# A change to a kernel

A Trainium2 kernel in raw Bass. Each change is traced through the code before it is run; then its result is given, and at the end why.

## The inputs

The reference program's inputs, by name, type and shape:

~~~text
L0_attn_x: float32 [8, 512, 128]
L0_attn_Wq: float32 [128, 128]
L0_attn_bq: float32 [128]
L0_attn_Wk: float32 [128, 128]
L0_attn_bk: float32 [128]
L0_attn_Wv: float32 [128, 128]
L0_attn_bv: float32 [128]
L0_attn_gamma: float32 [128]
L0_attn_beta: float32 [128]
L0_ffn_ln_scale: float32 [128]
L0_ffn_ln_bias: float32 [128]
L0_ffn_attn_w: float32 [128, 128]
L0_ffn_attn_b: float32 [128]
L0_ffn_gate_w: float32 [8, 128]
L0_ffn_w1: float32 [8, 128, 512]
L0_ffn_b1: float32 [8, 512]
L0_ffn_w2: float32 [8, 512, 128]
L0_ffn_b2: float32 [8, 128]
L0_ffn_next_w: float32 [128, 128]
L0_ffn_next_b: float32 [128]
~~~

## The kernel

This version passes the check below. Parts that the changes do not touch are left out, as marked.

~~~python
from contextlib import ExitStack
import concourse.bass as bass
from concourse import mybir
F32 = mybir.dt.float32
BF16 = mybir.dt.bfloat16
I32 = mybir.dt.int32
ALU = mybir.AluOpType
ACT = mybir.ActivationFunctionType
AX = mybir.AxisListType
P = 128
B, T, C = 8, 512, 128
HEADS, DH = 16, 8
E, HID = 8, 512
MB = 2
NT = B * T // P
TB = T // P
STEPS = B // MB
MT = NT // MB
LOADS = ((0, 2 * TB), (2 * TB, 2 * TB), (4 * TB, NT - 4 * TB))
GROUPS = ((0, 4 * TB), (4 * TB, 2 * TB), (6 * TB, 2 * TB))
FIRST = {t0 // TB: k for k, (t0, n) in enumerate(GROUPS)}
EC = T // 2
HC = HID // P
G = 4
NG = HEADS // G
PARTS = 3
VW = DH + 1
SPLIT = PARTS * PARTS * DH
MROW = SPLIT
LIVE = MROW + 1 + PARTS
BLOCK = 3
BAR_ROWS = 48
STACK = LIVE + BAR_ROWS
assert BAR_ROWS * BLOCK >= P and STACK <= P
QROWS = PARTS * DH + 1 + PARTS
BAR_KEYS = (0.0, 2.0 ** -37, 2.0 ** 13, 2.0 ** 63)
BAR_QUERIES = (-2.0 ** 62, -2.0 ** 12, -2.0 ** -38)
STORES = (PARTS + 1, 2 * PARTS - 1)
# ... lines 39 to 44 stand in the diff
TOP12 = -4096
class Tokens:
    def __init__(self, eng):
        self.eng, self.counts = eng, {}
    def next(self, sem, n=1):
        key = id(sem)
        count = self.counts.get(key, (sem, 0))[1] + n
        self.counts[key] = (sem, count)
        return count
    def settle(self):
        for sem, count in self.counts.values():
            self.eng.sem_inc(sem, -count)
        self.counts = {}
def rsqrt_newton(link, dve, y, t, a, steps):
    link(dve.tensor_scalar(t.bitcast(I32), a.bitcast(I32), 1, None, ALU.logical_shift_right))
    link(dve.tensor_scalar(y.bitcast(I32), t.bitcast(I32), -1, RSQRT_SEED, ALU.mult, ALU.add))
    for _ in range(steps):
        link(dve.tensor_tensor(t, y, y, ALU.mult))
        link(dve.tensor_tensor(t, t, a, ALU.mult))
        link(dve.tensor_scalar(t, t, -0.5, 1.5, ALU.mult, ALU.add))
        link(dve.tensor_tensor(y, y, t, ALU.mult))
def row_sum(link, dve, total, s16, s8, s4, s2, src):
    add = dve.tensor_tensor
    link(dve.tensor_reduce(s16, src.rearrange("p n (k l) -> p n l k", l=16), AX.X, ALU.add))
    v = s16.rearrange("p n (a b l) -> p n a b l", a=2, b=2)
    link(add(s8, v[:, :, :, 0, :], v[:, :, :, 1, :], ALU.add))
    link(add(s4, s8[:, :, 0, :], s8[:, :, 1, :], ALU.add))
    v = s4.rearrange("p n (a b) -> p n a b", b=2)
    link(add(s2, v[:, :, :, 0], v[:, :, :, 1], ALU.add))
    link(add(total, s2[:, :, 0], s2[:, :, 1], ALU.add))
# ... lines 75 to 77 left out
def build_program(nc, ctx, x, wq, wk, wv, wattn, wnext, w1, w2, cols, rows, out):
    def sb(name, shape, dt=F32, where=ctx):
        return where.enter_context(nc.sbuf_tensor(name, shape, dt))
    def sem(name):
        return ctx.enter_context(nc.semaphore(name))
# ... lines 83 to 86 left out
    mask_dram = nc.dram_tensor("mask_scratch", (NT, P), BF16, kind="Internal").ap()
    x_all = sb("x_all", [P, NT, C])
    xn_all = sb("xn_all", [P, NT, C])
    gate_all = sb("gate_all", [P, NT, C])
    v_all = sb("v_all", [P, NT, HEADS * VW])
    zero_all = sb("zero_all", [P, NT])
    live_all = sb("live_all", [P, NT])
    ones_b = sb("ones_b", [PARTS, T], BF16)
    ident = sb("ident", [P, P])
    ident_b = sb("ident_b", [P, P], BF16)
    bar_q = sb("bar_q", [BAR_ROWS, T], BF16)
    bar_k = sb("bar_k", [BAR_ROWS, T], BF16)
# ... lines 99 to 104 stand in the diff
    w1_sb = w1_room[:, :].rearrange("p (e h) -> p e h", e=E)
    w2_sb = w2_room[:, :].rearrange("p (e j d) -> p e j d", e=E, j=HC)
    def stack_of(room):
        return room[:, :].bitcast(BF16).rearrange("p (g h t) -> p g h t", g=NG, h=G)
# ... lines 109 to 115 stand in the diff
        for r in range(PARTS):
            n = QROWS if r == PARTS - 1 else PARTS * DH
            src = q_dram[bass.ds(b, 1), 0:n, G * g:G * g + G, :].rearrange("b r h t -> (b r) (h t)")
            sp.dma_start(qx[par][PARTS * DH * r:PARTS * DH * r + n, g].rearrange("p h t -> p (h t)"),
                         src).then_inc(stack_in[par][g], 16)
    def load_keys(sp, b, par, g):
        for r in range(PARTS):
            src = k_dram[bass.ds(b, 1), r:r + PARTS, :, G * g:G * g + G, :].rearrange("b p d h t -> (b p d) (h t)")
            sp.dma_start(kx[par][PARTS * DH * r:PARTS * DH * (r + 1), g].rearrange("p h t -> p (h t)"),
                         src).then_inc(stack_in[par][g], 16)
    def load_mask(sp, b, par, g, done):
        src = mask_dram[bass.ds(b * TB, TB), :].rearrange("n t -> (n t)")
        sp.dma_start(kx[par][MROW:MROW + 1, g],
                     src.unsqueeze(0).unsqueeze(0).broadcast_to([1, G, T])).then_inc(done, 16)
    def load_fixed(sp, par, g):
        sp.dma_start(kx[par][MROW + 1:LIVE, g],
                     ones_b[:, :].unsqueeze(1).broadcast_to([PARTS, G, T])).then_inc(fixed_in[par][g], 16)
# ... lines 133 to 138 stand in the diff
        def s1(name, shape, dt=F32):
            return sb(name, shape, dt, one)
        wq_sb, wk_sb, wv_sb = s1("wq_sb", [P, C]), s1("wk_sb", [P, C]), s1("wv_sb", [P, C])
        wattn_sb, wnext_sb = s1("wattn_sb", [P, C]), s1("wnext_sb", [P, C])
        cols_sb = s1("cols_sb", [P, cols.shape[1]])
        bq, bk, ln_scale, ln_bias, attn_b = (cols_sb[:, k:k + 1] for k in range(5))
        b2 = [cols_sb[:, 5 + e:6 + e] for e in range(E)]
        b1 = [[cols_sb[:, 5 + E + HC * e + j:6 + E + HC * e + j] for j in range(HC)] for e in range(E)]
        ones_p = s1("ones_p", [P, P], BF16)
        bias_rest = s1("bias_rest", [P, 2, C])
        bias_part = s1("bias_part", [P, PARTS, 2, C], BF16)
        bias_rows = s1("bias_rows", [P, 2, C], BF16)
        s16, s8, s4 = s1("s16", [P, NT, 16]), s1("s8", [P, NT, 2, 4]), s1("s4", [P, NT, 4])
        s2 = s1("s2", [P, NT, 2])
        win = s1("win", [P, NT, 4])
        small = s1("small", [P, 16, NT])
        cen, work = xn_all, gate_all
        quo = s1("quo", [P, TB, C])
        qhi = s1("qhi", [P, TB, C])
        qlo = s1("qlo", [P, TB, C])
        xl_st = s1("xl_st", [P, 2, TB, C])
        shift = s1("shift", [P, NT])
        xnT = s1("xnT", [P, 2, T])
        xlT = s1("xlT", [P, T])
        xaT = s1("xaT", [P, T])
        hid = s1("hid", [P, 2, HC, EC])
        eoT = s1("eoT", [P, T])
# ... lines 166 to 174 stand in the diff
        w_in, w_ffn_in = sem("w_in"), sem("w_ffn_in")
        blank, consts = sem("blank"), sem("consts")
        bars_ready = sem("bars_ready")
        dve_self, act_self = sem("dve_self"), sem("act_self")
        xn_ready, sums_ready = sem("xn_ready"), sem("sums_ready")
# ... lines 180 to 184 left out
        xa_done, h_done, eo_done, next_done = sem("xa_done"), sem("h_done"), sem("eo_done"), sem("next_done")
# ... lines 186 to 193 left out
        mask_ready, maskT_done, maskT_ready, mask_out = (sem(n) for n in (
            "mask_ready", "maskT_done", "maskT_ready", "mask_out"))
        mean, var, a, v2, y, y2, t, t2, s, sh, sl, r, nr, rem, t3 = (small[:, k, :] for k in range(15))
# ... lines 197 to 206 left out
        with nc.Block() as block:
            @block.sync
            def _(sp):
                for k, (t0, n) in enumerate(LOADS):
# ... lines 211 to 221 left out
                tok = Tokens(sp)
                for i in range(B - 1):
# ... lines 224 to 226 left out
                    if i == 1:
                        sp.wait_ge(bars_ready, 1)
                        for g in range(NG):
                            load_fixed(sp, 0, g)
# ... lines 231 to 236 stand in the diff
                pool.memset(ident_b[:, :], 0.0).then_inc(blank, 1)
                pool.memset(ones_p[:, :], 1.0).then_inc(blank, 1)
                pool.memset(ones_b[:, :], 1.0).then_inc(blank, 1)
# ... lines 240 to 248 left out
                pool.sem_inc(consts, 2)
                chain = [0]
                def link(ins):
                    chain[0] += 1
                    ins.then_inc(pool_self, 1)
                    pool.wait_ge(pool_self, chain[0])
# ... lines 255 to 260 left out
                for p in range(PARTS):
                    on_p = slice(32 * p, 32 * p + 1)
                    link(pool.tensor_copy(bias_rows[on_p, :, :], bias_part[on_p, p]))
                pool.sem_inc(bias_ready, 1)
# ... lines 265 to 267 left out
                def bar_rows():
# ... lines 269 to 279 left out
                    pool.sem_inc(bars_ready, 1)
# ... lines 281 to 297 left out
                def first_roots(tok, group):
# ... lines 299 to 317 left out
                    link(tt(s_, s_, t_, ALU.add))
                def root_halves(group):
                    at = slice(group[0], group[0] + group[1])
                    halves(s[:, at], sh[:, at], sl[:, at], t[:, at], t3[:, at])
                    pool.sem_inc(roots_ready, 1)
                def totals(tok, i):
                    at = slice(TB * i, TB * i + TB)
                    pool.wait_ge(lanes_ready, tok.next(lanes_ready))
                    v = s16[:, at, :].rearrange("p n (a b l) -> p n a b l", a=2, b=2)
                    link(tt(s8[:, at, :, :], v[:, :, :, 0, :], v[:, :, :, 1, :], ALU.add))
                    link(tt(s4[:, at, :], s8[:, at, 0, :], s8[:, at, 1, :], ALU.add))
                    v = s4[:, at, :].rearrange("p n (a b) -> p n a b", b=2)
                    link(tt(s2[:, at, :], v[:, :, :, 0], v[:, :, :, 1], ALU.add))
                    link(tt(rem[:, at], s2[:, at, 0], s2[:, at, 1], ALU.add))
                    link(pool.tensor_scalar(shift[:, at], rem[:, at], -1.0 / C, None, ALU.mult))
                    link(tt(shift[:, at], shift[:, at], y2[:, at], ALU.mult))
                    pool.sem_inc(sums_ready, 1)
                tok = Tokens(pool)
                for i in range(B):
# ... lines 337 to 343 left out
                    if i == 5:
                        root_halves(GROUPS[2])
                    if i == 1:
# ... lines 347 to 360 stand in the diff
                chain = [0]
                def link(ins):
                    chain[0] += 1
                    ins.then_inc(dve_self, 1)
                    dve.wait_ge(dve_self, chain[0])
                tt = dve.tensor_tensor
                def means(group):
                    at = slice(group[0], group[0] + group[1])
# ... lines 369 to 371 left out
                def centred(group):
                    t0, n = group
                    at = slice(t0, t0 + n)
                    xg = x_all[:, at, :]
                    link(tt(cen[:, at, :], xg, mean[:, at].unsqueeze(2).broadcast_to([P, n, C]), ALU.subtract))
                def variances(group):
                    at = slice(group[0], group[0] + group[1])
                    link(tt(work[:, at, :], cen[:, at, :], cen[:, at, :], ALU.mult))
                    link(dve.tensor_reduce(win[:, at, :], work[:, at, :].rearrange("p n (w k) -> p n w k", k=32),
                                           AX.X, ALU.add))
                    link(tt(var[:, at], win[:, at, 0], win[:, at, 1], ALU.add))
                    link(tt(var[:, at], var[:, at], win[:, at, 2], ALU.add))
                    link(tt(var[:, at], var[:, at], win[:, at, 3], ALU.add))
                    link(dve.tensor_scalar(a[:, at], var[:, at], 1.0 / C, 1e-5, ALU.mult, ALU.add))
                    link(dve.tensor_scalar(v2[:, at], var[:, at], (1.0 + 1e-5) / C, 1e-5 * 1e-5, ALU.mult, ALU.add))
                def seeds(group):
                    at = slice(group[0], group[0] + group[1])
                    both, bits, first = small[:, 2:4, at], small[:, 6:8, at], small[:, 4:6, at]
                    link(dve.tensor_scalar(bits.bitcast(I32), both.bitcast(I32), 1, None, ALU.logical_shift_right))
                    link(dve.tensor_scalar(first.bitcast(I32), bits.bitcast(I32), -1, RSQRT_SEED, ALU.mult, ALU.add))
                    dve.sem_inc(seeds_ready, 1)
                def roots(group):
# ... lines 394 to 407 left out
                    link(dve.scalar_tensor_tensor(out=rem_, in0=t_, scalar=-2.0, in1=rem_, op0=ALU.mult, op1=ALU.add))
# ... lines 409 to 411 left out
                    link(dve.scalar_tensor_tensor(out=s_, in0=t_, scalar=0.5, in1=s_, op0=ALU.mult, op1=ALU.add))
# ... lines 413 to 416 left out
                    dve.sem_inc(root_done, 1)
                def inverses(tok, group):
                    at = slice(group[0], group[0] + group[1])
# ... lines 420 to 422 left out
                def quotients(i):
                    tiles = slice(TB * i, TB * i + TB)
# ... lines 425 to 428 left out
                    for in0, by, in1, op, dst in (
                            (qhi, sh, cu, ALU.subtract, wu), (qlo, sh, wu, ALU.add, wu),
                            (qhi, sl, wu, ALU.add, wu), (qlo, sl, wu, ALU.add, wu),
                            (wu, nr, quo, ALU.add, xn_all[:, tiles, :])):
# ... lines 433 to 436 left out
                        link(ins)
                    dve.sem_inc(xn_ready, 1)
                def sums(i):
# ... lines 440 to 450 stand in the diff
                    dve.wait_ge(rest_ready, i + 1)
                def lows(tok, i):
                    dve.wait_ge(mid_ready, tok.next(mid_ready))
# ... lines 454 to 461 left out
                tok = Tokens(dve)
# ... lines 463 to 471 left out
                for i in range(B):
# ... lines 473 to 483 left out
                        seeds(GROUPS[2])
                    if i > 0:
                        rests(tok, i - 1)
# ... lines 487 to 495 stand in the diff
                link(dve.tensor_scalar(half[:, :, :], rows_sb[:, 2:4, :], 0.5, None, ALU.mult))
            @block.scalar
            def _(act):
                act.wait_ge(w_in, 16 * 6)
                act.wait_ge(consts, 1)
                act.sem_inc(vb_free, 1)
                for s in range(2):
                    act.sem_inc(parts_out[s][0], 16 * STORES[0])
                    act.sem_inc(parts_out[s][1], 16 * STORES[1])
                def second_norm(tok, i):
                    act.wait_ge(sums_ready, tok.next(sums_ready))
# ... lines 507 to 511 left out
                def norm_out(tok, n):
                    act.wait_ge(trx_done, tok.next(trx_done))
                    act.activation(xnT[:, n % 2, :], banks[:, TRX, :], ACT.Copy).then_inc(xnT_ready, 1)
                def second_out(tok):
                    act.wait_ge(trl_done, tok.next(trl_done))
                    act.activation(xlT[:, :], banks[:, TRL, :], ACT.Identity, bias=ln_bias,
                                   scale=ln_scale).then_inc(xlT_ready, 1)
                def product_out(tok):
                    act.wait_ge(xa_done, tok.next(xa_done))
                    act.activation(xaT[:, :], banks[:, XB, :], ACT.Identity, bias=attn_b).then_inc(xaT_ready, 1)
                def gelu_out(tok, i):
                    act.wait_ge(next_done, tok.next(next_done))
                    act.activation(gate_all[:, TB * i:TB * i + TB, :].rearrange("p n c -> p (n c)"), banks[:, VB, :],
# ... lines 525 to 531 left out
                def split(tok, i, o):
# ... lines 533 to 536 left out
                    act.activation(full[:, o, :], banks[:, QB + o, :], ACT.Relu, bias=bias)
                    act.activation(parts[:, i % 2, o, 0, :], banks[:, QB + o, :], ACT.Relu,
                                   bias=bias).then_inc(split_ready, 1)
                def values_out(tok, i):
                    act.wait_ge(v_done, tok.next(v_done))
                    at = slice(TB * i, TB * i + TB)
                    act.activation(v_all[:, at, :].rearrange("p n (h w) -> p n h w", w=VW)[:, :, :, 0:DH],
                                   banks[:, VB, :].rearrange("p (n h d) -> p n h d", n=TB, d=DH),
                                   ACT.Relu).then_inc(vb_free, 1)
                tok = Tokens(act)
# ... lines 547 to 553 left out
                values_out(tok, 0)
                for i in range(B):
                    n, last = i % STEPS, i == B - 1
                    if i > 0:
# ... lines 558 to 566 stand in the diff
                        for j in range(HC):
                            if j % 2 == 0:
                                act.wait_ge(h_done, tok.next(h_done))
                            ins = act.activation(hid[:, h, j, :],
                                                 banks[:, bank + j // 2, EC * (j % 2):EC * (j % 2) + EC],
                                                 ACT.Gelu, bias=b1[2 * n + h][j])
                        ins.then_inc(hid_ready, 1)
                    if last:
                        mids(tok, i)
                    if not last:
                        second_norm(tok, i + 1)
                    act.wait_ge(eo_done, tok.next(eo_done))
                    for h in range(2):
                        ins = act.activation(eoT[:, EC * h:EC * h + EC], banks[:, XB, EC * h:EC * h + EC],
                                             ACT.Identity, bias=b2[2 * n + h])
                    ins.then_inc(eoT_ready, 1)
                    if not last:
# ... lines 584 to 587 left out
            def _(pe):
                mm = pe.matmul
                pe.wait_ge(w_in, 16 * 6)
                pe.wait_ge(consts, 2)
                def normed(tok, i):
                    pe.wait_ge(xn_ready, tok.next(xn_ready))
                    for k in range(TB):
                        ins = pe.transpose(banks[:, TRX, P * k:P * k + P], xn_all[:, TB * i + k, :], ident[:, :])
                    ins.then_inc(trx_done, 1)
                def second_normed(tok, i):
                    pe.wait_ge(xl_ready, tok.next(xl_ready))
                    for k in range(TB):
                        ins = pe.transpose(banks[:, TRL, P * k:P * k + P], xl_st[:, i % 2, k, :], ident[:, :])
                    ins.then_inc(trl_done, 1)
                def projections(tok, i):
                    xT = xnT[:, i % 2, :]
                    mm(banks[:, QB, :], wq_sb[:, :], xT, start=True, stop=True).then_inc(q_done, 1)
                    mm(banks[:, KB, :], wk_sb[:, :], xT, start=True, stop=True).then_inc(k_done, 1)
                    pe.wait_ge(vb_free, tok.next(vb_free))
                    bias_first(0)
                    for k in range(TB):
                        ins = mm(banks[:, VB, P * k:P * k + P], xT[:, P * k:P * k + P], wv_sb[:, :],
                                 start=False, stop=(k == TB - 1))
                    ins.then_inc(v_done, 1)
                def attn_product(tok, n):
                    pe.wait_ge(xlT_ready, tok.next(xlT_ready))
                    mm(banks[:, XB, :], wattn_sb[:, :], xlT[:, :], start=True, stop=False)
                    if n > 0:
                        pe.wait_ge(xnT_ready, tok.next(xnT_ready))
                    mm(banks[:, XB, :], ident[:, :], xnT[:, n % 2, :], start=False, stop=True).then_inc(xa_done, 1)
                def bias_first(row):
                    return mm(banks[:, VB, :], ones_p[:, :],
                              bias_rows[:, row:row + 1, :].broadcast_to([P, TB, C]), start=True, stop=False)
                def hold(n):
# ... lines 622 to 627 stand in the diff
                    for k in range(TB):
                        ins = mm(banks[:, VB, P * k:P * k + P], eoT[:, P * k:P * k + P], wnext_sb[:, :],
                                 start=False, stop=(k == TB - 1))
                    ins.then_inc(next_done, 1)
                tok = Tokens(pe)
                pe.wait_ge(bias_ready, 1)
                pe.wait_ge(root_done, 1)
                hold(HELD)
# ... lines 636 to 638 left out
                second_normed(tok, 0)
                attn_product(tok, 0)
                for i in range(B):
# ... lines 642 to 651 stand in the diff
                    for h in range(2):
                        bank = H0B if h == 0 else QB
                        if h == 1:
                            pe.wait_ge(vb_free, tok.next(vb_free))
                        for j in range(HC):
                            ins = mm(banks[:, bank + j // 2, EC * (j % 2):EC * (j % 2) + EC],
                                     w1_sb[:, 2 * n + h, P * j:P * j + P], xaT[:, EC * h:EC * h + EC],
# ... lines 659 to 670 stand in the diff
                        normed(tok, i + 1)
# ... lines 672 to 686 stand in the diff
            at = c * T
            for k, heads in parts_of:
                for h in heads:
                    KPLACE[k, h] = at
                    at += T - P * k
# ... lines 692 to 705 stand in the diff
        ots = s2b("ots", [P, T])
        rec = s2b("rec", [P, TB, G, 2])
        att = s2b("att", [P, TB, C])
        res = s2b("res", [P, TB, C])
        seed = s2b("seed", [P, 2, TB])
        newton = s2b("newton", [P, TB])
        mix = s2b("mix", [P, 2, TB, C])
        mixed = s2b("mixed", [P, TB, C])
        gate = s2b("gate", [P, TB, C])
        last_gate = s2b("last_gate", [P, TB, C])
        factors = s2b("factors", [P, 2, TB, C])
        stats = s2b("stats2", [P, TB, 6])
        aggr = s2b("aggr2", [P, TB, 2])
        bits = s2b("bits", [P, TB])
        mrow_in = [sem("mrow_in0"), sem("mrow_in1")]
        s_done, s_free = sem("s_done"), sem("s_free")
# ... lines 722 to 730 left out
        with nc.Block() as block:
            @block.sync
            def _(sp):
                def maxima(tok, par, g):
                    sp.wait_ge(mT_ready, tok.next(mT_ready))
                    sp.dma_start(qx[par][MROW + 1:LIVE, g].rearrange("p h (n t) -> p (h n) t", t=P),
                                 mT[:, g % 2, :]).then_inc(mrow_in[g % 2], 16)
# ... lines 738 to 741 left out
                def batch(tok, b):
                    par, last = b % 2, b == B - 1
# ... lines 744 to 747 left out
                    for g in range(NG):
# ... lines 749 to 752 left out
                        if not last:
# ... lines 754 to 756 left out
                            if b == 1:
                                store_keys(sp, B - 1, range(g, 2 * PARTS - 1, NG))
                        if g == 0 and b >= 2:
                            store(tok, b - 2)
                    if last:
# ... lines 762 to 770 left out
                tok = Tokens(sp)
# ... lines 772 to 774 left out
                maxima(tok, 0, 0)
# ... lines 776 to 778 left out
            def _(pool):
                tt = pool.tensor_tensor
                chain = [0]
                def link(ins):
                    chain[0] += 1
# ... lines 784 to 790 stand in the diff
                    link(tt(mneg[:, 1], mneg[:, 0], part[0], ALU.subtract))
                    link(pool.tensor_copy(part[1], mneg[:, 1]))
                    tt(part[2], mneg[:, 1], part[1], ALU.subtract).then_inc(mparts_ready, 1)
                def values_in(b, g):
                    pool.tensor_copy(vg[:, g, :, :, VW * (g % 2):VW * (g % 2 + 1)],
                                     v_all[:, b * TB:b * TB + TB, G * VW * g:G * VW * (g + 1)].rearrange(
                                         "p n (h w) -> p n h w", w=VW))
                def normalise(tok):
                    var, y = seed[:, 0], seed[:, 1]
                    pool.wait_ge(stats_ready, tok.next(stats_ready))
                    for _ in range(3):
                        link(tt(newton[:, :], y, y, ALU.mult))
                        link(tt(newton[:, :], newton[:, :], var, ALU.mult))
                        link(pool.tensor_scalar(newton[:, :], newton[:, :], -0.5, 1.5, ALU.mult, ALU.add))
# ... lines 805 to 807 left out
                    pool.sem_inc(res_free, 1)
                def gate_in(tok, b):
# ... lines 810 to 812 left out
                    link(tt(into[:, :, :], into[:, :, :], gel, ALU.add))
                def scaled():
                    link(tt(mix[:, 0], mix[:, 1], half[:, 0:1, :].broadcast_to([P, TB, C]), ALU.mult))
                    link(tt(mix[:, 1], mix[:, 0], half[:, 1:2, :].broadcast_to([P, TB, C]), ALU.add))
                def mix_out(b):
                    at = bass.ds(b * TB, TB)
                    link(tt(mix[:, 0], mix[:, 1], gate[:, :, :], ALU.mult))
                    pool.sem_inc(gate_free, 1)
                    if b > 0:
                        pool.wait_ge(out_stored, 16 * b)
                    tt(mixed[:, :, :], mix[:, 0], x_all[:, at, :], ALU.add).then_inc(out_ready, 1)
                def last_factors(tok, b):
                    at = bass.ds(b * TB, TB)
                    link(tt(factors[:, 1], last_gate[:, :, :], half[:, 1:2, :].broadcast_to([P, TB, C]), ALU.mult))
                    link(tt(factors[:, 1], factors[:, 1], x_all[:, at, :], ALU.add))
                    link(tt(factors[:, 0], last_gate[:, :, :], half[:, 0:1, :].broadcast_to([P, TB, C]), ALU.mult))
                    pool.sem_inc(factors_ready, 1)
                def batch(tok, b):
                    first, last = b == 0, b == B - 1
                    for g in range(NG):
                        if not (last and g >= NG - 2):
                            maxima(NG * b + g + 2)
                        if g == 0 and not first:
                            values_in(b, NG - 1)
                        if g > 0 and not last:
# ... lines 838 to 844 left out
                        if last and g == 2:
                            gate_in(tok, b)
                            last_factors(tok, b)
                        if g == 3 and not first:
                            mix_out(b - 1)
# ... lines 850 to 862 stand in the diff
            def _(dve):
                chain = [0]
                def link(ins):
                    chain[0] += 1
                    ins.then_inc(dve_self, 1)
                    dve.wait_ge(dve_self, chain[0])
                tt = dve.tensor_tensor
                slots = [0]
                def chunk(tok, u, c):
                    q, heads = SCHUNKS[c]
                    w = P * (q + 1)
                    dve.wait_ge(s_done, tok.next(s_done))
                    dve.tensor_reduce(mx[:, u % 2, heads[0]:heads[-1] + 1, q],
                                      banks[:, S0 + slots[0] % SLOTS, 0:w * len(heads)].rearrange(
                                          "p (h k) -> p h k", k=w), AX.X, ALU.max).then_inc(s_free, 1)
                    slots[0] += 1
                def attended(tok, pair):
                    dve.wait_ge(otr_done, tok.next(otr_done))
                    v = banks[:, S0 + slots[0] % SLOTS, :].rearrange("p (n j w) -> p n j w", n=TB, j=G)[
                        :, :, :, 0:VP].rearrange("p n j (u w) -> p n j u w", u=2)
                    link(dve.reciprocal(rec[:, :, :, :], v[:, :, :, :, DH]))
                    for u in range(2):
                        at = G * DH * (2 * pair + u)
                        ins = tt(att[:, :, at:at + G * DH].rearrange("p n (j d) -> p n j d", d=DH), v[:, :, :, u, 0:DH],
                                 rec[:, :, :, u].unsqueeze(3).broadcast_to([P, TB, G, DH]), ALU.mult)
                    ins.then_inc(s_free, 1)
                    slots[0] += 1
                def last_rows():
                    link(dve.tensor_scalar(seed[:, 0], aggr[:, :, 1], 1e-8, None, ALU.add))
                    rsqrt_newton(link, dve, seed[:, 1], bits[:, :], seed[:, 0], 3)
                    dve.wait_ge(factors_ready, 2)
                    for k in range(0, TB, 2):
# ... lines 895 to 900 left out
                        tt(mixed[:, two, :], res[:, two, :], factors[:, 1, two, :], ALU.add).then_inc(half_out, 1)
                def batch_stats(tok, b, piece):
                    if piece == 0:
                        dve.wait_ge(res_free, tok.next(res_free))
                        dve.wait_ge(s_free, SLOTS + slots[0])
# ... lines 906 to 919 left out
                    if piece == 3:
                        link(dve.tensor_scalar(seed[:, 0], aggr[:, :, 1], 1e-8, None, ALU.add))
                        rsqrt_newton(link, dve, seed[:, 1], bits[:, :], seed[:, 0], 0)
                        dve.sem_inc(stats_ready, 1)
                def batch(tok, b):
                    first, last = b == 0, b == B - 1
                    for g in range(NG):
                        for c in range(NS):
                            if not (last and g >= NG - 2):
                                chunk(tok, g + 2, c)
# ... lines 930 to 933 left out
                            if not first:
                                for piece, at in enumerate(((0, 9), (1, 3), (1, 6), (1, 9))):
                                    if (g, c) == at:
                                        batch_stats(tok, b - 1, piece)
                    if last:
                        dve.wait_ge(s_free, SLOTS + slots[0])
                        attended(tok, 1)
                        for piece in range(3):
                            batch_stats(tok, b, piece)
                        last_rows()
# ... lines 944 to 952 stand in the diff
            def _(act):
                places = [0]
                def bank():
                    places[0] += 1
                    return ST0 + (places[0] - 1) % RING
                def maxima(tok, u):
                    act.wait_ge(mt_done, tok.next(mt_done))
                    act.activation(mT[:, u % 2, :], banks[:, bank(), :].bitcast(BF16)[0:PARTS * G * TB, 0:P],
                                   ACT.Copy).then_inc(exp_done, 1)
                    act.wait_ge(exp_done, RING + places[0])
                    act.sem_inc(mT_ready, 1)
# ... lines 964 to 968 left out
                def output(tok):
                    act.wait_ge(ot_done, tok.next(ot_done))
                    act.activation(ots[:, :], banks[:, OT, :], ACT.Copy).then_inc(ots_ready, 1)
                def batch(tok, b):
                    first, last = b == 0, b == B - 1
                    for g in range(NG):
                        for j in range(NK):
# ... lines 976 to 980 left out
                            act.activation(pt[:, T * j:T * j + T], banks[:, bank(), :],
# ... lines 982 to 990 left out
                    if last:
                        output(tok)
                act.sem_inc(exp_done, RING)
                act.sem_inc(gate_free, 1)
                tok = Tokens(act)
                maxima(tok, 0)
# ... lines 997 to 999 left out
            def _(pe):
                mm = pe.matmul
                slots, places = [0], [0]
                def slot(tok):
                    pe.wait_ge(s_free, tok.next(s_free))
                    slots[0] += 1
                    return S0 + (slots[0] - 1) % SLOTS
                def place(tok):
                    pe.wait_ge(exp_done, tok.next(exp_done))
                    places[0] += 1
                    return ST0 + (places[0] - 1) % RING
                def chunk(tok, par, u, c):
                    q, heads = SCHUNKS[c]
                    g, w = u % NG, P * (q + 1)
                    by = par if u < NG else 1 - par
                    bank = slot(tok)
                    for i, h in enumerate(heads):
                        o = banks[:, bank, w * i:w * i + w]
                        if q > 0:
                            mm(o[:, 0:w - P], qx[by][0:LIVE, g, h, P * q:P * q + P], kx[by][0:LIVE, g, h, 0:w - P],
                               start=True, stop=True)
# ... lines 1021 to 1026 stand in the diff
                                 ident_b[:, :]).then_inc(mt_done, 1)
                def keys(tok, par, g, j):
                    bank, at = place(tok), 0
                    for k, heads in KCHUNKS[j]:
                        n = T - P * k
                        for h in heads:
                            o = banks[:, bank, at:at + n]
                            if k < TB - 1:
                                mm(o[:, P:n], kx[par][0:LIVE, g, h, P * k:P * k + P],
                                   qx[par][0:LIVE, g, h, P * k + P:T], start=True, stop=True)
                            ins = mm(o[:, 0:P], kx[par][0:STACK, g, h, P * k:P * k + P],
                                     qx[par][0:STACK, g, h, P * k:P * k + P], start=True, stop=True)
                            at += n
                    ins.then_inc(st_done, 1)
                def values(u, part):
                    g = u % NG
                    blocks, behind = part
                    pe.wait_ge(exp_done, shown(u, behind - 1))
                    for k in blocks:
                        n = T - P * k
                        for h in range(G):
                            ins = mm(banks[32 * h:32 * h + VP, OT, P * k:T], vg[:, g, k, h, :],
                                     pt[:, KPLACE[k, h]:KPLACE[k, h] + n], start=(k == 0 and g % 2 == 0),
                                     stop=(k == TB - 1 and g % 2 == 1), skip_group_check=True)
                    ins.then_inc(early_free if part is EARLY else late_free if g % 2 == 0 else ot_done, 1)
                def outputs(tok):
                    bank = slot(tok)
                    pe.wait_ge(ots_ready, tok.next(ots_ready))
                    for k in range(TB):
                        ins = pe.transpose(banks[:, bank, P * k:P * k + P], ots[:, P * k:P * k + P], ident[:, :])
                    ins.then_inc(otr_done, 1)
                def batch(tok, b):
                    par, first, last = b % 2, b == 0, b == B - 1
                    for g in range(NG):
                        u = NG * b + g
                        ahead = u + 2 < UNITS
                        pe.wait_ge(mrow_in[g % 2], tok.next(mrow_in[g % 2], 16))
                        if ahead:
                            if u + 2 < 2 * NG:
                                pe.wait_ge(fixed_in[(u + 2) // NG][(u + 2) % NG], 48)
                            loaded = stack_in[par if g + 2 < NG else 1 - par][(g + 2) % NG]
                            pe.wait_ge(loaded, tok.next(loaded, UNIT_DMAS))
# ... lines 1069 to 1074 left out
                        if ahead:
                            chunk(tok, par, g + 2, 2)
                        keys(tok, par, g, 3)
                        if ahead:
                            chunk(tok, par, g + 2, 3)
                        if u > 0:
                            values(u - 1, LATE)
                        if ahead:
                            chunk(tok, par, g + 2, 4)
                        if u + 1 < UNITS:
                            maxima(tok, g + 1)
                        keys(tok, par, g, 4)
                        if ahead:
                            chunk(tok, par, g + 2, 5)
                        keys(tok, par, g, 5)
                        if ahead:
                            chunk(tok, par, g + 2, 6)
# ... lines 1092 to 1094 left out
                        if ahead:
                            chunk(tok, par, g + 2, 7)
                            chunk(tok, par, g + 2, 8)
                        keys(tok, par, g, 7)
                        if ahead:
                            chunk(tok, par, g + 2, 9)
                        keys(tok, par, g, 8)
                        values(u, EARLY)
                        keys(tok, par, g, 9)
                        if ahead:
                            chunk(tok, par, g + 2, 10)
                    if last:
# ... lines 1107 to 1121 stand in the diff
_ROWS = ["L0_attn_bv", "L0_ffn_next_b", "L0_attn_gamma", "L0_attn_beta"]
def kernel(**inputs):
    import numpy as np
    import concourse.bacc as bacc
    from concourse.bass_utils import run_bass_kernel_spmd
    a = {k: np.asarray(v) for k, v in inputs.items()}
    b1 = a["L0_ffn_b1"].reshape(E * HC, P)
# ... lines 1129 to 1146 left out
~~~

## The check

Each version is built for the chip and then run in the instruction-level simulator with its race detector on. The run must end, and the outputs must be finite and agree with the reference within bounds. A version can fail by a data race, a semaphore race, a deadlock, NaN or inf, wrong values, a read of memory that it has not written, or a refusal by the build. The simulator fills memory that was never written with NaN and refuses most reads of bytes that still belong to an earlier tile.

## Change 1, to the kernel above

~~~diff
--- before.py
+++ after.py
@@ -39,6 +39,8 @@
 BIG = 2.0 ** 100
 HELD = 22
 LATE_ROWS = {2: 6}
+MASKED = (B // 2 + 1, B - 1)
+FIRST_PLACES = ((1, 2, 3, 5, 6, 7), (1, 2, 4, 5, 6))
 IDLE_PRODUCTS = 8
 SCALE = float(DH) ** -0.5
 RSQRT_SEED = 0x5F3759DF
@@ -99,6 +101,7 @@
     q_fixed = sb("q_fixed", [HEADS, 1 + PARTS, T], BF16)
     rows_sb = sb("rows_sb", [P, 4, C])
     half = sb("half", [P, 2, C])
+    mx = sb("mx", [P, 2, G, TB])
     UNIT_DMAS = 16 * (2 * PARTS + 1)
     w1_room, w2_room = sb("w1_room", [P, E * HID]), sb("w2_room", [P, E * HC * C])
     assert NG * G * T == 2 * E * HID == 2 * E * HC * C
@@ -109,7 +112,7 @@
     q_own, k_own = sb("q_own", [P, E * HID]), sb("k_own", [P, E * HID])
     qx, kx = [stack_of(q_own), stack_of(w1_room)], [stack_of(k_own), stack_of(w2_room)]
     stack_in = [[sem(f"stack_in{par}_{g}") for g in range(NG)] for par in range(2)]
-    mask_in = sem("first_mask_in")
+    mask_in = sem("second_mask_out")
     fixed_in = [[sem(f"fixed_in{par}_{g}") for g in range(NG)] for par in range(2)]
     banks = ctx.enter_context(nc.psum_tensor("banks", [P, 8, 512], F32))
     def load_queries(sp, b, par, g):
@@ -133,6 +136,10 @@
         for stack, bar in ((kx[par], bar_k), (qx[par], bar_q)):
             sp.dma_start(stack[LIVE:STACK, g],
                          bar[:, :].unsqueeze(1).broadcast_to([BAR_ROWS, G, T])).then_inc(fixed_in[par][g], 16)
+    SCHUNKS = ([(3, (h,)) for h in range(G)] + [(2, (h,)) for h in range(G)]
+               + [(1, (0, 1)), (1, (2, 3)), (0, tuple(range(G)))])
+    NS = len(SCHUNKS)
+    AHEAD = 2
     SLOTS, RING = 4, 3
     S0, ST0, OT = 0, SLOTS, SLOTS + RING
     with ExitStack() as one:
@@ -166,9 +173,11 @@
         full = s1("full", [P, 2, T])
         rest = s1("rest", [P, 2, T])
         mask_b = s1("mask_b", [P, NT], BF16)
-        maskT = s1("maskT", [NT, P], BF16)
+        maskT = s1("maskT", [NT // 2, 2, P], BF16)
         parts = s1("parts", [P, 2, 2, PARTS, T], BF16)
         TRX, TRL, QB, KB, VB, XB, H0B = range(7)
+        FIRST_BANKS = (TRL, TRX)
+        first_done, first_free = sem("first_done"), sem("first_free")
         x_in = [sem(f"x_in{k}") for k in range(len(LOADS))]
         rows_in, bias_ready = sem("rows_in"), sem("bias_ready")
         pool_self = sem("pool_self")
@@ -231,6 +240,12 @@
                     if 2 <= i < 2 + NG:
                         load_queries(sp, 0, 0, i - 2)
                         load_keys(sp, 0, 0, i - 2)
+                    if i == B // 2:
+                        sp.wait_ge(maskT_ready, 1)
+                        sp.dma_start(mask_dram[0:NT // 2, :], maskT[:, 0]).then_inc(mask_out, 16)
+                        sp.wait_ge(mask_out, 16)
+                        for g in range(NG):
+                            load_mask(sp, 0, 0, g, stack_in[0][g])
             @block.gpsimd
             def _(pool):
                 pool.memset(ident[:, :], 0.0).then_inc(blank, 1)
@@ -347,14 +362,9 @@
                         first_roots(tok, GROUPS[1])
                     if i == 4:
                         first_roots(tok, GROUPS[2])
-                pool.wait_ge(maskT_ready, 1)
-                pool.dma_start(mask_dram, maskT[:, :]).then_inc(mask_out, 16)
-                pool.wait_ge(mask_out, 16)
-                for g in range(NG):
-                    load_mask(pool, 0, 0, g, mask_in)
-                pool.wait_ge(mask_in, 16 * NG)
-                for g in range(NG):
-                    pool.sem_inc(stack_in[0][g], 16)
+                pool.wait_ge(maskT_ready, 2)
+                pool.dma_start(mask_dram[NT // 2:NT, :], maskT[:, 1]).then_inc(mask_in, 16)
+                pool.wait_ge(mask_in, 16)
                 pool.sem_inc(blank, -10)
             @block.vector
             def _(dve):
@@ -440,11 +450,20 @@
                     tiles = slice(TB * i, TB * i + TB)
                     dve.tensor_reduce(s16[:, tiles, :], xn_all[:, tiles, :].rearrange("p n (k l) -> p n l k", l=16),
                                       AX.X, ALU.add).then_inc(lanes_ready, 1)
-                def masks():
-                    dve.wait_ge(sums_ready, B)
-                    link(dve.tensor_scalar(zero_all[:, :], rem[:, :], 0.0, None, ALU.is_equal))
-                    link(dve.tensor_scalar(live_all[:, :], zero_all[:, :], -1.0, 1.0, ALU.mult, ALU.add))
-                    dve.tensor_scalar(mask_b[:, :], zero_all[:, :], -BIG, None, ALU.mult).then_inc(mask_ready, 1)
+                def masks(part):
+                    at = slice(NT // 2 * part, NT // 2 * (part + 1))
+                    dve.wait_ge(sums_ready, B // 2 * (part + 1))
+                    link(dve.tensor_scalar(zero_all[:, at], rem[:, at], 0.0, None, ALU.is_equal))
+                    link(dve.tensor_scalar(live_all[:, at], zero_all[:, at], -1.0, 1.0, ALU.mult, ALU.add))
+                    dve.tensor_scalar(mask_b[:, at], zero_all[:, at], -BIG, None, ALU.mult).then_inc(mask_ready, 1)
+                def first_maxima(tok, u, chunks):
+                    for c in chunks:
+                        q, heads = SCHUNKS[c]
+                        w = P * (q + 1)
+                        dve.wait_ge(first_done, tok.next(first_done))
+                        dve.tensor_reduce(mx[:, u, heads[0]:heads[-1] + 1, q],
+                                          banks[:, FIRST_BANKS[c % 2], 0:w * len(heads)].rearrange(
+                                              "p (h k) -> p h k", k=w), AX.X, ALU.max).then_inc(first_free, 1)
                 def rests(tok, i):
                     dve.wait_ge(split_ready, tok.next(split_ready, 2))
                     tt(rest[:, :, :], full[:, :, :], parts[:, i % 2, :, 0, :], ALU.subtract).then_inc(rest_ready, 1)
@@ -487,9 +506,15 @@
                     if i == 1:
                         dve.wait_ge(x_in[2], 16)
                         statistics(GROUPS[1])
-                masks()
+                    if i == B // 2:
+                        masks(0)
+                masks(1)
+                first_maxima(tok, 0, range(NS))
                 lows(tok, B - 2)
+                first_maxima(tok, 1, range(3))
                 rests(tok, B - 1)
+                first_maxima(tok, 1, range(3, NS))
+                dve.wait_ge(first_free, AHEAD * NS)
                 lows(tok, B - 1)
                 link(dve.memset(banks[:, OT, :], 0.0))
                 dve.wait_ge(rows_in, 16)
@@ -558,9 +583,9 @@
                         split(tok, i, 0)
                         split(tok, i, 1)
                         values_out(tok, i)
-                    if last:
-                        act.wait_ge(maskT_done, 1)
-                        act.activation(maskT[:, :], banks[:, TRX, :].bitcast(BF16)[0:NT, 0:P],
+                    if i in MASKED:
+                        act.wait_ge(maskT_done, tok.next(maskT_done))
+                        act.activation(maskT[:, MASKED.index(i)], banks[:, TRX, :].bitcast(BF16)[0:NT // 2, 0:P],
                                        ACT.Copy).then_inc(maskT_ready, 1)
                     for h in range(2):
                         bank = H0B if h == 0 else QB
@@ -622,6 +647,21 @@
                     for _ in range(n):
                         mm(banks[:, TRX, :], ones_p[:, :], bias_rows[:, 0:1, :].broadcast_to([P, TB, C]),
                            start=True, stop=True)
+                def first_chunk(u, c):
+                    if c == 1:
+                        pe.wait_ge(maskT_ready, u + 1)
+                    if c > 1:
+                        pe.wait_ge(first_free, NS * u + c - 1)
+                    q, heads = SCHUNKS[c]
+                    w = P * (q + 1)
+                    for k, h in enumerate(heads):
+                        o = banks[:, FIRST_BANKS[c % 2], w * k:w * k + w]
+                        if q > 0:
+                            mm(o[:, 0:w - P], qx[0][0:LIVE, u, h, P * q:P * q + P], kx[0][0:LIVE, u, h, 0:w - P],
+                               start=True, stop=True)
+                        ins = mm(o[:, w - P:w], qx[0][0:STACK, u, h, P * q:P * q + P],
+                                 kx[0][0:STACK, u, h, w - P:w], start=True, stop=True)
+                    ins.then_inc(first_done, 1)
                 def next_product():
                     pe.wait_ge(eoT_ready, tok.next(eoT_ready))
                     bias_first(1).then_inc(w2_done, 1)
@@ -642,10 +682,17 @@
                     n = i % STEPS
                     if i > 0:
                         projections(tok, i)
-                    if i == B - 1:
-                        pe.wait_ge(mask_ready, 1)
-                        pe.transpose(banks[:, TRX, :].bitcast(BF16)[0:NT, 0:P], mask_b[:, :],
+                    if i in MASKED:
+                        part = MASKED.index(i)
+                        pe.wait_ge(mask_ready, part + 1)
+                        pe.transpose(banks[:, TRX, :].bitcast(BF16)[0:NT // 2, 0:P],
+                                     mask_b[:, NT // 2 * part:NT // 2 * (part + 1)],
                                      ident_b[:, :]).then_inc(maskT_done, 1)
+                    ahead = i >= B - AHEAD
+                    if ahead:
+                        u = i - (B - AHEAD)
+                        pe.wait_ge(fixed_in[0][u], 48)
+                        pe.wait_ge(stack_in[0][u], UNIT_DMAS)
                     pe.wait_ge(xaT_ready, tok.next(xaT_ready))
                     if i == 0:
                         pe.wait_ge(w_ffn_in, 32)
@@ -659,12 +706,19 @@
                                      start=True, stop=True)
                             if j % 2 == 1:
                                 ins.then_inc(h_done, 1)
+                            if ahead and HC * h + j in FIRST_PLACES[0]:
+                                first_chunk(u, FIRST_PLACES[0].index(HC * h + j))
                     for h in range(2):
                         pe.wait_ge(hid_ready, tok.next(hid_ready))
                         for j in range(HC):
                             ins = mm(banks[:, XB, EC * h:EC * h + EC], w2_sb[:, 2 * n + h, j, :],
                                      hid[:, h, j, :], start=(j == 0), stop=(j == HC - 1))
-                    ins.then_inc(eo_done, 1)
+                            if h == 1 and j == HC - 1:
+                                ins.then_inc(eo_done, 1)
+                            if ahead and HC * h + j in FIRST_PLACES[1]:
+                                first_chunk(u, len(FIRST_PLACES[0]) + FIRST_PLACES[1].index(HC * h + j))
+                    if ahead and i < B - 1:
+                        pe.wait_ge(first_free, NS * (u + 1))
                     if i < B - 1:
                         hold(LATE_ROWS.get(i + 1, 0))
                         second_normed(tok, i + 1)
@@ -672,15 +726,14 @@
                     next_product()
                     if i < B - 1:
                         attn_product(tok, i + 1)
+                pe.wait_ge(first_free, AHEAD * NS)
                 hold(IDLE_PRODUCTS)
     with ExitStack() as two:
         def s2b(name, shape, dt=F32):
             return sb(name, shape, dt, two)
-        SCHUNKS = ([(3, (h,)) for h in range(G)] + [(2, (h,)) for h in range(G)]
-                   + [(1, (0, 1)), (1, (2, 3)), (0, tuple(range(G)))])
         KCHUNKS = ([((0, (h,)),) for h in range(G)] + [((2, (0, 1)),), ((2, (2, 3)),)]
                    + [((1, (h,)), (3, (h,))) for h in range(G)])
-        NS, NK = len(SCHUNKS), len(KCHUNKS)
+        NK = len(KCHUNKS)
         EARLY, LATE = ((0, 2), 6), ((1, 3), NK)
         KPLACE = {}
         for c, parts_of in enumerate(KCHUNKS):
@@ -692,14 +745,13 @@
             assert at == (c + 1) * T
         UNITS = B * NG
         def released(u):
-            return SLOTS + NS * (u + 1) + max(0, (u - 2) // 2)
+            return SLOTS + NS * (u + 1 - AHEAD) + max(0, (u - 2) // 2)
         def shown(u, j):
             ahead = 1 if j < 4 or u == UNITS - 1 else 2
             return RING + ahead + (NK + 1) * u + j + 1
         VP = 2 * VW
         vg = s2b("vg", [P, NG, TB, G, VP])
         pt = s2b("pt", [P, NK * T])
-        mx = s2b("mx", [P, 2, G, TB])
         mneg = s2b("mneg", [P, 2, G * TB])
         mparts = s2b("mparts", [P, 2, P], BF16)
         mT = s2b("mT", [PARTS * G * TB, 2, P], BF16)
@@ -784,7 +836,8 @@
                     ins.then_inc(pool_self, 1)
                     pool.wait_ge(pool_self, chain[0])
                 def maxima(u):
-                    pool.wait_ge(s_free, released(u))
+                    if u >= AHEAD:
+                        pool.wait_ge(s_free, released(u))
                     part = [mparts[:, u % 2, G * TB * p:G * TB * (p + 1)] for p in range(PARTS)]
                     link(pool.tensor_scalar(mneg[:, 0], mx[:, u % 2].rearrange("p h n -> p (h n)"), -1.0, None, ALU.mult))
                     link(pool.tensor_copy(part[0], mneg[:, 0]))
@@ -850,13 +903,13 @@
                     if last:
                         pool.wait_ge(out_stored, 16 * b)
                         pool.sem_inc(factors_ready, 1)
+                link(pool.memset(mparts[:, :, :], 0.0))
+                tok = Tokens(pool)
+                maxima(0)
                 link(pool.memset(vg[:, :, :, :, :], 0.0))
                 for g in range(NG):
                     values_in(0, g)
-                link(pool.memset(mparts[:, :, :], 0.0))
-                tok = Tokens(pool)
-                for u in range(2):
-                    maxima(u)
+                maxima(1)
                 for b in range(B):
                     batch(tok, b)
             @block.vector
@@ -944,9 +997,6 @@
                 dve.sem_inc(s_free, SLOTS)
                 dve.sem_inc(res_free, 1)
                 tok = Tokens(dve)
-                for u in range(2):
-                    for c in range(NS):
-                        chunk(tok, u, c)
                 for b in range(B):
                     batch(tok, b)
             @block.scalar
@@ -1021,6 +1071,9 @@
                         ins = mm(o[:, w - P:w], qx[by][0:STACK, g, h, P * q:P * q + P],
                                  kx[by][0:STACK, g, h, w - P:w], start=True, stop=True)
                     ins.then_inc(s_done, 1)
+                def hold(n):
+                    for _ in range(n):
+                        mm(banks[:, S0, :], qx[0][0:LIVE, 0, 0, 0:P], kx[0][0:LIVE, 0, 0, :], start=True, stop=True)
                 def maxima(tok, u):
                     pe.wait_ge(mparts_ready, tok.next(mparts_ready))
                     pe.transpose(banks[:, place(tok), :].bitcast(BF16)[:, 0:P], mparts[:, u % 2],
@@ -1107,15 +1160,10 @@
                         values(UNITS - 1, LATE)
                         outputs(tok)
                 tok = Tokens(pe)
-                for u in range(2):
-                    pe.wait_ge(fixed_in[0][u], 48)
-                    pe.wait_ge(stack_in[0][u], tok.next(stack_in[0][u], UNIT_DMAS))
-                    for c in range(NS):
-                        chunk(tok, 0, u, c)
-                        mm(banks[:, ST0 + RING - 1, :], qx[0][0:LIVE, u, 0, 0:P], kx[0][0:LIVE, u, 0, :],
-                           start=True, stop=True)
-                        if (u, c) == (1, 5):
-                            maxima(tok, 0)
+                for u in range(AHEAD):
+                    tok.next(stack_in[0][u], UNIT_DMAS)
+                hold(IDLE_PRODUCTS)
+                maxima(tok, 0)
                 for b in range(B):
                     batch(tok, b)
 _COLS = ["L0_attn_bq", "L0_attn_bk", "L0_ffn_ln_scale", "L0_ffn_ln_bias", "L0_ffn_attn_b"]
~~~

### Trace

1. Hunks in order.
   - Constants `MASKED` = (5, 7) and `FIRST_PLACES` (6 + 5 entries).
   - `mx` moves to the outer stack. `mask_in` is renamed. `SCHUNKS` and `NS` move up; `AHEAD` is new.
   - `maskT` becomes [16, 2, 128]. `FIRST_BANKS` = (TRL, TRX). Semaphores `first_done`, `first_free` are new.
   - SP at i == 4 stores mask half 0 and loads the mask rows of batch 0. Pool stores only half 1.
   - DVE: `masks(part)`, `first_maxima`. ACT: two `maskT` copies. PE: `first_chunk` in iterations 6 and 7, two mask transposes, waits on `first_free`.
   - Second phase: `released` shifted, Pool start reordered, units 0 and 1 removed from DVE and PE, PE `hold` on bank S0.

2. Sizes. `SCHUNKS` has 4 + 4 + 2 + 1 = 11 entries, so NS = 11 = 6 + 5 places. First-phase growth is 256 bytes for `maskT` and 128 for `mx`, per partition; the second phase is neutral. Growth is small; no sum is made here.

3. Are the mask values complete at i == 4? `masks(0)` waits `sums_ready` >= 4 and reads `rem[:, 0:16]`, written by totals 0 to 3. Root groups still active use tiles 16 and up. The bits then pass through `link`. The order of `sums` in the DVE loop is in left-out lines; the wait needs only batches 0 to 3. `masks(1)` waits 8, as the old `masks` did.

4. TRX at i = 5. Could the transpose destroy `normed(5)`? `attn_product(5)` at the end of i = 4 waits `xnT_ready`, so ACT has read TRX. The transpose writes [16, 128] bf16, from `mask_b` of 16 columns. ACT copies it before the Gelu activations; PE waits both `hid_ready` increments before `normed(6)`. The Trainium skill states ScalarE is strict FIFO, so the copy is behind PE. At i = 7, `first_chunk` c == 1 waits `maskT_ready` >= 2 before TRX is reused.

5. The mask DMA. SP waits `maskT_ready` 1, stores rows 0 to 15, waits `mask_out` 16, then loads rows 0 to 3 into each group. `stack_in[0][g]` receives 3 query, 3 key and 1 mask DMAs: 112 = `UNIT_DMAS`. Could an early mask completion satisfy a wait? The only target is the full 112, so no subset meets it. ACT's later write is `maskT[:, 1]`, other bytes than SP's source. Pool's rows 16 to 31 are disjoint from rows 0 to 3 and are waited through `mask_in` 16 before the block ends.

6. Does SP's wait cycle? It sits after the work of i = 4; ACT's copy at i = 5 needs PE's transpose and `mask_ready` 1, neither needing an SP store later than batch 3 (slot parity of `parts`). PE at i = 6 then waits `stack_in[0][0]` and `fixed_in[0][0]` 48; loads for groups 0 and 1 were issued at i = 2 and 3, the mask at 4. Acyclic in the printed lines.

7. Bank reuse in `first_chunk`. Even c uses TRL, odd c TRX. c = 2, u = 0 waits `first_free` 1, c = 3 waits 2, c = 10 waits 9; for u = 1, c = 2 waits 12. Each is exactly the release of chunk c - 2. c = 0 at i = 6: `second_out(6)` was waited through `xlT_ready`. c = 1 at i = 6: TRX was read under `xnT_ready`. Before `second_normed(7)` and `normed(7)` PE waits `first_free` 11. So no PE write meets a DVE read in one bank × quadrant.

8. Deadlock at PE i = 6? c = 2 stands after j = 3, h = 0, and needs DVE past its loop and `masks(1)`. DVE's i = 7 trip does `rests(6)`, which needs `split_ready` of batch 6, from `projections(6)` already issued. `masks(1)` needs `totals(7)`, on Pool from DVE lanes. `h_done` for h = 0 is raised before c = 2. Chunks 6 to 10 follow `hid_ready`, which needs ACT only. Waits inside `quotients` and the ACT head are left out; nothing printed closes a cycle.

9. Deadlock at i = 7? DVE order: maxima(0), `lows(6)`, c 0 to 2, `rests(7)`, c 3 to 10, wait 22, `lows(7)`. PE c = 2 waits 12, c = 3 waits 13, c = 4 waits 14; all are among DVE's first three. The last `h_done` comes before c = 5, which waits 15, after `rests(7)`; that needs `split(7)`, earlier on ACT than the Gelus. `mids(7)` follows the Gelus and needs `rests(7)`, already reachable. `lows(6)` needs mids of batch 6; its position on ACT is left out, but the old order also had it before `rests(7)`. Closed on the printed lines.

10. OT memset. Bank 7 is the second hidden bank of h = 0. The memset still follows `lows(7)`, whose `mid_ready` comes after ACT's reads of bank 7.

11. Second-phase counts. DVE and PE `slots` both start at 0, so banks agree. `released(2)` = 4 + 11 = 15: four initial plus the 11 chunks of unit 2. `released(4)` = 4 + 33 + 1, counting one `attended`, matching the old offset minus 22. PE's `tok.next(stack_in[0][u], UNIT_DMAS)` without a wait leaves 112, so unit 8 waits 224. `shown` is unchanged because `maxima(0)` still takes one place.

12. Who writes `mx` for units 0 and 1? `first_maxima` under the outer name, completed by `dve.wait_ge(first_free, 22)` and the block end. Could unit 2 overwrite `mx[:, 0]` before Pool reads it? PE issues unit 2 only after `mrow_in[0]`, which follows from `maxima(0)`. Unit 3 likewise waits `mrow_in[1]`.

13. Pool reorder. Does `vg` still arrive before PE `values(0, EARLY)`? `maxima(0)` no longer covers `values_in`. PE runs `maxima(tok, 1)` after chunk 4, before `values(u, EARLY)`; it waits `mparts_ready` 2, raised after `values_in`. Each Q7 core takes its instructions in order, so completion on all cores covers the copies. `mparts` memset is linked before `maxima(0)`.

14. PE `hold` reads `qx[0][0:LIVE, 0, 0]`, whose rows 73 to 75 SP rewrites with maxima. That DMA needs `mT_ready`, from `mt_done`, from the transpose after `hold` on PE; matmuls complete in program order. S0 has no reader yet.

15. Operands: bf16 matmul inputs and fp32 PSUM output of at most 512 columns as in the old chunks; DVE reduces PSUM to SBUF. `start=True` on disjoint columns accumulates nothing.

16. Riskiest accesses are the shared TRL/TRX banks, closed by `pe.wait_ge(first_free, NS * u + c - 1)` and the `NS * (u + 1)` wait; next is `vg`, closed by `maxima(tok, 1)`. The residual risk is a cycle in left-out waits. The forecast is that the version passes.

Verdict before the run: it passes the check (chance of passing: 82 in 100).

### Result

The version passed the check. It also gave the right result on a Trainium2 chip.

## Why change 1 passed

A near version failed with a data race:

~~~text
PsumBankConflict: PSUM bank conflict (core 0): DVE READ(banks) and the earlier PE WRITE(banks) both use PSUM bank 7, partitions 0-31, and nothing orders them: the earlier instruction is PE instruction #282 and engine DVE is only synchronized with PE instructions through #278.
Prior Instruction I-1830 :  PE Matmult out=[dt.float32@banks_set+3840:[[4096, 128], [1, 256]]] in=[dt.float32@xaT_set:[[512, 128], [1, 256]], dt.float32@w1_room_set+2432:[[4096, 128], [1, 128]]] start_tensor_calc=True stop_tensor_calc=True tile_size=(128, 128) tile_position=(0, 0)  update:S[h_done]++1
[cut]
~~~

From that version to this one (the hunks that bear on the fault; 3 others are left out):

~~~diff
--- before.py
+++ after.py
@@ -177,5 +177,5 @@
         parts = s1("parts", [P, 2, 2, PARTS, T], BF16)
         TRX, TRL, QB, KB, VB, XB, H0B = range(7)
-        FIRST_BANKS = (OT, TRX, TRL)
+        FIRST_BANKS = (TRL, TRX)
         first_done, first_free = sem("first_done"), sem("first_free")
         x_in = [sem(f"x_in{k}") for k in range(len(LOADS))]
@@ -463,5 +463,5 @@
                         dve.wait_ge(first_done, tok.next(first_done))
                         dve.tensor_reduce(mx[:, u, heads[0]:heads[-1] + 1, q],
-                                          banks[:, FIRST_BANKS[c % 3], 0:w * len(heads)].rearrange(
+                                          banks[:, FIRST_BANKS[c % 2], 0:w * len(heads)].rearrange(
                                               "p (h k) -> p h k", k=w), AX.X, ALU.max).then_inc(first_free, 1)
                 def rests(tok, i):
@@ -649,10 +649,12 @@
                            start=True, stop=True)
                 def first_chunk(u, c):
-                    if c > 2:
-                        pe.wait_ge(first_free, NS * u + c - 2)
+                    if c == 1:
+                        pe.wait_ge(maskT_ready, u + 1)
+                    if c > 1:
+                        pe.wait_ge(first_free, NS * u + c - 1)
                     q, heads = SCHUNKS[c]
                     w = P * (q + 1)
                     for k, h in enumerate(heads):
-                        o = banks[:, FIRST_BANKS[c % 3], w * k:w * k + w]
+                        o = banks[:, FIRST_BANKS[c % 2], w * k:w * k + w]
                         if q > 0:
                             mm(o[:, 0:w - P], qx[0][0:LIVE, u, h, P * q:P * q + P], kx[0][0:LIVE, u, h, 0:w - P],
~~~

The riskiest new access is the score chunk placed between matmuls of the w1 product. `FIRST_PLACES` puts chunk 0 after j = 1, with j = 2 and j = 3 of h = 0 still to come. Those go to `banks[:, bank + j // 2, ...]` with `H0B` = 6, so to bank 7, which is `OT`.

The near version had `FIRST_BANKS = (OT, TRX, TRL)`, so chunk 0 went to bank 7. No wait held j = 2 or j = 3 until DVE had reduced it. The message's write starts at offset 3840 = 7 * 512 + 256, the second half of bank 7. Its weights start at 2432 = 4 * 512 + 3 * 128. That is expert 4, j = 3, so h = 0 and `n` = 2, which is i = 2 or 6; only i = 6 places a score chunk there. DVE was ordered only through #278, likely chunk 0's last matmul.

Here `FIRST_BANKS = (TRL, TRX)` gives banks 1 and 0. The w1 product uses 6 and 7, then 2 and 3, and the w2 product uses 5. With two banks, chunk c follows the release of chunk c - 2, as `pe.wait_ge(first_free, NS * u + c - 1)` demands. `maskT_ready` guards TRX before chunk 1.

The deciding rule is in the message and the Trainium skill's PSUM page: two engines on one bank × quadrant need an order.

The trace in hindsight. The forecast was right. Step 7 decided it by checking the TRL and TRX handovers, and its counts hold: waits 1, 2, 9 and 12, and 11 before `second_normed(7)`. 

Step 7 leaves a gap: it never sets the w1 output banks against `FIRST_BANKS`, which is where the near version failed. Step 10 did name bank 7 as the second hidden bank, but only for the memset. The wait for 22 before PE's closing `hold`, which writes TRX, was also passed over.

Steps 3, 6, 8 and 9 rested partly on left-out lines. The pass settles their deadlock doubts for the simulated program, and the chip run gave the right result.

To carry over. When new matmul output is interleaved into a running product and another engine reads it, list the banks that the product's remaining matmuls will write, and check that the new output's bank is not among them or is released by a wait first.
